# Inter-chunk state product: lower-chunk operands mirrored into the opposite partition half by SBUF-to-SBUF DMAs, with the two chunk halves merged into one matmul loop and the stores rescheduled

A Trainium2 kernel in raw Bass, reviewed for correctness before it was run.

## The reference

~~~python
import numpy as np
import jax
import jax.numpy as jnp
def _softmax(x, axis=-1):
    return jax.nn.softmax(x, axis=axis)
def _gelu(x):
    return jax.nn.gelu(x, approximate=True)
def _silu(x):
    return jax.nn.silu(x)
def _sigmoid(x):
    return jax.nn.sigmoid(x)
def _layernorm(x, axis=-1, eps=1e-05):
    m = jnp.mean(x, axis=axis, keepdims=True)
    v = jnp.var(x, axis=axis, keepdims=True)
    return (x - m) / jnp.sqrt(v + eps)
def _scatter_add(tgt, idx, src, axis=0):
    return tgt.at[idx].add(src)
def _segment_sum(src, seg, n):
    return jax.ops.segment_sum(src, seg, n)
kernel_name = 'mk_recurrent_d1_jaxref_r8_47ee75'
def setup_inputs(seed: int=0):
    np.random.seed(seed)
    _w = jnp.asarray
    def _L0_attn_setup():
        import jax, jax.numpy as jnp
        import numpy as np
        EPS = 1e-05
        CHUNK = 128
        def lightning_attn(q, k, v, ld, chunk=CHUNK):
            b, n, h, d = q.shape
            nc = n // chunk
            idx = jnp.arange(chunk)
            diff = idx[:, None] - idx[None, :]
            mask = diff >= 0
            D = jnp.exp(ld[:, None, None] * jnp.where(mask, diff, 0)) * mask
            q_decay = jnp.exp(ld[None, :] * (idx + 1)[:, None])
            k_decay = jnp.exp(ld[None, :] * (chunk - 1 - idx)[:, None])
            chunk_decay = jnp.exp(ld * chunk)
            qc = jnp.moveaxis(q.reshape(b, nc, chunk, h, d), 1, 0)
            kc = jnp.moveaxis(k.reshape(b, nc, chunk, h, d), 1, 0)
            vc = jnp.moveaxis(v.reshape(b, nc, chunk, h, d), 1, 0)
            def step(S, inp):
                qb, kb, vb = inp
                scores = jnp.einsum('bchd,bshd->bhcs', qb, kb) * D[None]
                o_intra = jnp.einsum('bhcs,bshd->bchd', scores, vb)
                o_inter = jnp.einsum('bchd,bhde->bche', qb, S) * q_decay[None, :, :, None]
                S_new = chunk_decay[None, :, None, None] * S + jnp.einsum('bshd,bshe->bhde', kb * k_decay[None, :, :, None], vb)
                return (S_new, o_intra + o_inter)
            S0 = jnp.zeros((b, h, d, d), dtype=q.dtype)
            S_final, oc = jax.lax.scan(step, S0, (qc, kc, vc))
            out = jnp.moveaxis(oc, 0, 1).reshape(b, n, h, d)
            return (out, S_final)
        def group_rmsnorm_fused_gate(o, gate, w, num_heads):
            b, n, d = o.shape
            hd = d // num_heads
            o = o * jax.nn.sigmoid(gate)
            og = o.reshape(b, n, num_heads, hd)
            og = og * jax.lax.rsqrt(jnp.mean(og * og, axis=-1, keepdims=True) + EPS)
            return og.reshape(b, n, d) * w
        key = jax.random.key(seed)
        ks = jax.random.split(key, 10)
        B, N, D, H = (2, 512, 256, 16)
        HD = D // H
        s = 1.0 / np.sqrt(D)
        x = jax.random.normal(ks[0], (B, N, D), dtype=jnp.float32)
        log_decay = -jax.random.uniform(ks[1], (H,), dtype=jnp.float32, minval=0.01, maxval=1.0)
        Wq = jax.random.normal(ks[2], (D, D), dtype=jnp.float32) * s
        Wk = jax.random.normal(ks[3], (D, D), dtype=jnp.float32) * s
        Wv = jax.random.normal(ks[4], (D, D), dtype=jnp.float32) * s
        Wo = jax.random.normal(ks[5], (D, D), dtype=jnp.float32) * s
        Wg1 = jax.random.normal(ks[6], (D, HD), dtype=jnp.float32) * s
        Wg2 = jax.random.normal(ks[7], (HD, D), dtype=jnp.float32) / np.sqrt(HD)
        norm_w = jnp.ones((D,), dtype=jnp.float32)
        return {'x': x, 'log_decay': log_decay, 'Wq': Wq, 'Wk': Wk, 'Wv': Wv, 'Wo': Wo, 'Wg1': Wg1, 'Wg2': Wg2, 'norm_w': norm_w}
    _L0_attn_in = _L0_attn_setup()
    def _L0_ffn_setup():
        import jax, jax.numpy as jnp
        import numpy as np
        FP8 = jnp.float8_e4m3fn
        key = jax.random.key(seed)
        k1, k2 = jax.random.split(key)
        input1 = jax.random.normal(k1, (2, 512, 256), dtype=jnp.float32)
        input2 = jax.random.normal(k2, (256, 256), dtype=jnp.float32)
        scale = jnp.array(0.5, dtype=jnp.float32)
        scale1 = jnp.array(0.5, dtype=jnp.float32)
        return {'input1': input1, 'input2': input2, 'scale': scale, 'scale1': scale1}
    _L0_ffn_in = _L0_ffn_setup()
    _d = {'L0_attn_x': _L0_attn_in['x'], 'L0_attn_log_decay': _L0_attn_in['log_decay'], 'L0_attn_Wq': _L0_attn_in['Wq'], 'L0_attn_Wk': _L0_attn_in['Wk'], 'L0_attn_Wv': _L0_attn_in['Wv'], 'L0_attn_Wo': _L0_attn_in['Wo'], 'L0_attn_Wg1': _L0_attn_in['Wg1'], 'L0_attn_Wg2': _L0_attn_in['Wg2'], 'L0_attn_norm_w': _L0_attn_in['norm_w'], 'L0_ffn_input2': _L0_ffn_in['input2'], 'L0_ffn_scale': _L0_ffn_in['scale'], 'L0_ffn_scale1': _L0_ffn_in['scale1']}
    _x0 = _d['L0_attn_x']
    _d['L0_attn_x'] = jax.random.normal(jax.random.fold_in(jax.random.key(seed), 1), (4, 512, 256), dtype=_x0.dtype)
    del _x0
    return _d
def reference(L0_attn_x, L0_attn_log_decay, L0_attn_Wq, L0_attn_Wk, L0_attn_Wv, L0_attn_Wo, L0_attn_Wg1, L0_attn_Wg2, L0_attn_norm_w, L0_ffn_input2, L0_ffn_scale, L0_ffn_scale1):
    def _L0_attn_ref(x, log_decay, Wq, Wk, Wv, Wo, Wg1, Wg2, norm_w):
        import jax, jax.numpy as jnp
        import numpy as np
        EPS = 1e-05
        CHUNK = 128
        def lightning_attn(q, k, v, ld, chunk=CHUNK):
            b, n, h, d = q.shape
            nc = n // chunk
            idx = jnp.arange(chunk)
            diff = idx[:, None] - idx[None, :]
            mask = diff >= 0
            D = jnp.exp(ld[:, None, None] * jnp.where(mask, diff, 0)) * mask
            q_decay = jnp.exp(ld[None, :] * (idx + 1)[:, None])
            k_decay = jnp.exp(ld[None, :] * (chunk - 1 - idx)[:, None])
            chunk_decay = jnp.exp(ld * chunk)
            qc = jnp.moveaxis(q.reshape(b, nc, chunk, h, d), 1, 0)
            kc = jnp.moveaxis(k.reshape(b, nc, chunk, h, d), 1, 0)
            vc = jnp.moveaxis(v.reshape(b, nc, chunk, h, d), 1, 0)
            def step(S, inp):
                qb, kb, vb = inp
                scores = jnp.einsum('bchd,bshd->bhcs', qb, kb) * D[None]
                o_intra = jnp.einsum('bhcs,bshd->bchd', scores, vb)
                o_inter = jnp.einsum('bchd,bhde->bche', qb, S) * q_decay[None, :, :, None]
                S_new = chunk_decay[None, :, None, None] * S + jnp.einsum('bshd,bshe->bhde', kb * k_decay[None, :, :, None], vb)
                return (S_new, o_intra + o_inter)
            S0 = jnp.zeros((b, h, d, d), dtype=q.dtype)
            S_final, oc = jax.lax.scan(step, S0, (qc, kc, vc))
            out = jnp.moveaxis(oc, 0, 1).reshape(b, n, h, d)
            return (out, S_final)
        def group_rmsnorm_fused_gate(o, gate, w, num_heads):
            b, n, d = o.shape
            hd = d // num_heads
            o = o * jax.nn.sigmoid(gate)
            og = o.reshape(b, n, num_heads, hd)
            og = og * jax.lax.rsqrt(jnp.mean(og * og, axis=-1, keepdims=True) + EPS)
            return og.reshape(b, n, d) * w
        b, n, d = x.shape
        H = log_decay.shape[0]
        hd = d // H
        q = jax.nn.silu(jnp.einsum('bnd,de->bne', x, Wq).reshape(b, n, H, hd))
        k = jax.nn.silu(jnp.einsum('bnd,de->bne', x, Wk).reshape(b, n, H, hd))
        v = jax.nn.silu(jnp.einsum('bnd,de->bne', x, Wv).reshape(b, n, H, hd))
        o, _ = lightning_attn(q, k, v, log_decay)
        o = o.reshape(b, n, d)
        gate = jnp.einsum('bnk,kd->bnd', jnp.einsum('bnd,dk->bnk', x, Wg1), Wg2)
        o = group_rmsnorm_fused_gate(o, gate, norm_w, H)
        return jnp.einsum('bnd,de->bne', o, Wo)
    def _L0_ffn_ref(input1, input2, scale, scale1):
        import jax, jax.numpy as jnp
        import numpy as np
        FP8 = jnp.float8_e4m3fn
        q1 = (input1 * scale).astype(FP8)
        q2 = (input2 * scale1).astype(FP8)
        d1 = q1.astype(jnp.float32) * (1.0 / scale)
        d2 = q2.astype(jnp.float32) * (1.0 / scale1)
        return jnp.einsum('bmk,kn->bmn', d1, d2)
    x = L0_attn_x
    xn = _layernorm(x, axis=-1)
    s = _L0_attn_ref(xn, L0_attn_log_decay, L0_attn_Wq, L0_attn_Wk, L0_attn_Wv, L0_attn_Wo, L0_attn_Wg1, L0_attn_Wg2, L0_attn_norm_w)
    g = _silu(_L0_ffn_ref(xn, L0_ffn_input2, L0_ffn_scale, L0_ffn_scale1))
    x = x + s * g
    return x
_drawn_inputs = setup_inputs
def setup_inputs(seed=0):
    import zlib
    import numpy as np
    out = dict(_drawn_inputs(seed))
    spreads = {'L0_attn_norm_w': (1.0, 0.2)}
    factors = {}
    for name, (base, spread) in spreads.items():
        noise = np.random.default_rng([zlib.crc32(name.encode()), seed]).standard_normal(out[name].shape)
        drawn = base * np.exp(spread * noise) if base else spread * noise
        out[name] = jnp.asarray(drawn.astype(out[name].dtype))
    for name, factor in factors.items():
        out[name] = (out[name] * factor).astype(out[name].dtype)
    return out
~~~

## The kernel before

This version passed the check below.

Parts that the change does not touch are left out, as marked.

~~~python
from contextlib import ExitStack
import concourse.bass as bass
from concourse import mybir
F32 = mybir.dt.float32
F32R = mybir.dt.float32r
BF16 = mybir.dt.bfloat16
I32 = mybir.dt.int32
ALU = mybir.AluOpType
ACT = mybir.ActivationFunctionType
AX_X = mybir.AxisListType.X
P = 128
EPS = 1e-5
def layer_kernel(nc, x, log_decay, Wq, Wk, Wv, Wo, Wg1, Wg2, norm_w, W2, scale, scale1, out):
    B, N, D = x.shape
    H = log_decay.shape[0]
    E = D // H
    NB = N // P
    KH = D // P
    HH = H // KH
    C = P // 2
    GR = Wg1.shape[1]
    S = 2
    T = S * P
    W = KH * T
    PAIRS = B // S
    STEPS = PAIRS * NB
    RS_STEPS = 11
    assert (P, NB, KH, HH, E, GR, PAIRS) == (128, 4, 2, 8, 16, 16, 2)
    E4_MIN = 2.0 ** -6
    E4_MAGIC = 1.5 * 2.0 ** 20
    E4_OVER = (2.0 ** 127) / 232.0
    with ExitStack() as ctx:
        def sb(name, shape, dt=F32):
            return ctx.enter_context(nc.sbuf_tensor(name, shape, dt))
        def sem(name):
            return ctx.enter_context(nc.semaphore(name))
# ... lines 37 to 92 left out
        neg_mean = sb("neg_mean", [P, S])
        rstd = sb("rstd", [P, 2, S])
        shift = sb("shift", [P, 2, S])
        xn = sb("xn", [P, 2, S, D])
        xT_hi = sb("xT_hi", [P, 2, KH, T], F32R)
        xT_lo = sb("xT_lo", [P, 2, KH, T], F32R)
        e4_y = sb("e4_y", [P, 2, W])
        e4_exp = sb("e4_exp", [P, W])
        e4_magic = sb("e4_magic", [P, 2, W])
        e4_sum = sb("e4_sum", [P, W])
        e4_q = sb("e4_q", [P, W], BF16)
        xqT = sb("xqT", [P, 2, KH, T], BF16)
        q_silu = sb("q_silu", [P, KH, T])
        q_par = sb("q_par", [P, 2, 2, KH, T])
        qd = sb("qd", [P, 2, KH, T])
        k_nat = sb("k_nat", [P, S, D])
        kd = sb("kd", [P, 2, S, D])
        kT = sb("kT", [P, 2, KH, T])
        v_par = sb("v_par", [P, 2, 2 * (W + E)])
        g1T = sb("g1T", [P, T], F32R)
        gate_tanh = sb("gate_tanh", [P, 2, 2, 4 * C])
        ffn_silu = sb("ffn_silu", [P, 3, S * D])
        probs = sb("probs", [P, 4, S, 4 * C])
        state_mid = sb("state_mid", [P, PAIRS, KH, S, C])
        state_end = sb("state_end", [P, PAIRS, KH, S, C])
        own_mid = sb("own_mid", [P, 2, KH, S, C])
        own_end = sb("own_end", [P, 2, PAIRS, KH, S, C])
        og = sb("og", [P, 2, 2, 4 * C])
        og_sq = sb("og_sq", [P, 2, 4 * C])
        og_rs = sb("og_rs", [P, C])
        rs_hi = sb("rs_hi", [P, C], F32R)
        rs_spread = sb("rs_spread", [P, 4, C], F32R)
        on = sb("on", [P, 2, KH, T])
        sg = sb("sg", [P, 2, S * D])
        y = sb("y", [P, 2, S, D])
        b_s = ctx.enter_context(nc.psum_tensor("b_s", [P, 1024], F32))
        b_o = ctx.enter_context(nc.psum_tensor("b_o", [P, 1024], F32))
        b_x = ctx.enter_context(nc.psum_tensor("b_x", [P, 512], F32))
        b_q = ctx.enter_context(nc.psum_tensor("b_q", [P, 512], F32))
        b_kv = ctx.enter_context(nc.psum_tensor("b_kv", [P, 1024], F32))
        b_k = b_kv[:, 0:512]
        b_v = b_kv[:, 512:1024]
        ps_score = [b_s[:, 0:512], b_s[:, 512:1024], b_o[:, 0:512], b_o[:, 512:1024]]
        ps_over = b_s[:, 0:W]
        ps_ffn = b_s[:, 0:512].rearrange("p (s n) -> p s n", s=S)
        ps_gate = b_s[:, 512:1024].rearrange("p (k t) -> p k t", k=KH)
        ps_o = b_o[:].rearrange("p (c z) -> p c z", c=2)[:, :, 0:256]
        ps_xT = b_x[:].rearrange("p (k t) -> p k t", k=KH)
        ps_sum, rs_var, rs_half, rs_err, rs_full, rs_pair = (b_x[:, m * C:m * C + C] for m in range(6))
        ps_rs = b_x[:].rearrange("p (k t) -> p k t", k=KH)
        ps_q = b_q[:].rearrange("p (k t) -> p k t", k=KH)
        ps_out = b_q[:].rearrange("p (s n) -> p s n", s=S)
        ps_ffn0 = b_q[:].rearrange("p (s n) -> p s n", s=S)
        ps_u = [b[:, 0:W // 2].rearrange("p (k s e) -> p k s e", k=KH, s=S) for b in (b_q, b_k)]
        ps_k = b_k[:].rearrange("p (s n) -> p s n", s=S)
# ... lines 148 to 200 left out
        s_over = sem("e4_over_ready")
        s_xqT = sem("xqT_ready")
        s_qps = sem("q_in_psum")
        s_q = sem("q_silu_ready")
        s_qpar = sem("q_par_ready")
        s_qd = sem("qd_ready")
        s_kps = sem("k_in_psum")
        s_k = sem("k_ready")
        s_kd = sem("kd_ready")
        s_kTps = sem("kT_in_psum")
        s_kT = sem("kT_ready")
        s_g1ps = sem("g1_in_psum")
        s_g1hi = sem("g1_hi_ready")
        s_g1lo = sem("g1_lo_ready")
        s_vps = sem("v_in_psum")
        s_v = sem("v_ready")
        s_gateps = sem("gate_in_psum")
        s_gate = sem("gate_tanh_ready")
        s_ffnps = sem("ffn_in_psum")
        s_ffn = sem("ffn_silu_ready")
        s_score = sem("scores_in_psum")
        s_probs = sem("probs_ready")
        s_u = sem("state_steps_in_psum")
        s_mid = sem("state_mid_ready")
        s_end = sem("state_end_ready")
        s_ownmid = sem("own_mid_ready")
        s_ownend = sem("own_end_ready")
        s_ops = sem("o_in_psum")
        s_og = sem("og_ready")
        s_sq = sem("og_sq_ready")
        s_sum = sem("head_sums_in_psum")
        s_rs = sem("og_rs_steps")
        s_spread = sem("rs_spread_ready")
        s_rsps = sem("rs_in_psum")
        s_on = sem("on_ready")
        s_outps = sem("out_in_psum")
        s_sg = sem("sg_ready")
        s_lastsg = sem("last_sg_ready")
        s_lasty = sem("last_y_ready")
        s_laststored = sem("last_y_stored")
        s_y = sem("y_ready")
        s_stored = [sem(f"y_stored_{n}") for n in range(2)]
        def need(eng, s, v):
            if v > 0:
                eng.wait_ge(s, v)
        def known(n):
            return 0 <= n < STEPS
        def pair(n):
            return n % PAIRS
        def pos(n):
            return n // PAIRS
        def x_tiles(n):
            first = S * NB * pair(n) + pos(n)
            return slice(first, first + NB + 1, NB)
        def mids(n):
            return n + 1
        def ends(n):
            return min(n + 1, STEPS - PAIRS)
        x_v = x.rearrange("b (c p) d -> p (b c) d", p=P)
        out_v = out.rearrange("b (c p) d -> p (b c) d", p=P)
        block = ctx.enter_context(nc.Block())
        @block.sync
        def _(sp):
            def load_w(n, w):
                sp.dma_start(w_f32[:, n], w.rearrange("(k p) n -> p k n", p=P)).then_inc(s_w[n], 16)
            sp.dma_start(x_sb[:, x_tiles(0), :], x_v[:, x_tiles(0), :]).then_inc(s_x[0], 16)
            sp.dma_start(ld_row[:], log_decay.unsqueeze(0).broadcast_to([P, H])).then_inc(s_ld, 16)
            load_w(0, Wq)
            load_w(1, Wk)
            sp.dma_start(scales[:, 0:1], scale.unsqueeze(0).broadcast_to([P, 1])).then_inc(s_scale[0], 16)
            sp.dma_start(x_sb[:, x_tiles(1), :], x_v[:, x_tiles(1), :]).then_inc(s_x[1], 16)
            load_w(2, Wv)
            sp.dma_start(wg1_f32[:], Wg1.rearrange("(k p) n -> p k n", p=P)).then_inc(s_wg1, 16)
            sp.wait_ge(s_pool, 13)
            for r in range(4):
                sp.dma_start(wg2_f32[32 * r:32 * r + GR, :], Wg2).then_inc(s_wg2, 16)
            sp.dma_start(scales[:, 1:2], scale1.unsqueeze(0).broadcast_to([P, 1])).then_inc(s_scale[1], 16)
            sp.dma_start(w2_f32[:], W2.rearrange("(k p) n -> p k n", p=P)).then_inc(s_w2, 16)
            for p in range(PAIRS):
                for s in range(S):
                    b = S * p + s
                    sp.dma_start(x_sb[:, b * NB + 1:b * NB + NB, :], x_v[:, b * NB + 1:b * NB + NB, :]).then_inc(s_x[2 + p], 16)
            sp.dma_start(wo_f32[:], Wo.rearrange("(k p) n -> p k n", p=P)).then_inc(s_wo, 16)
            for kk in range(KH):
                sp.dma_start(nw_col[:, kk:kk + 1], norm_w[kk * P:kk * P + P].unsqueeze(1)).then_inc(s_wo, 16)
            for n in range(STEPS - 1):
                sp.wait_ge(s_y, n + 1)
                sp.dma_start(out_v[:, x_tiles(n), :], y[:, n % 2]).then_inc(s_stored[n % 2], 16)
            last = x_tiles(STEPS - 1)
            for s in range(S):
                sp.wait_ge(s_lasty, s + 1)
                sp.dma_start(out_v[:, last.start + NB * s, :], y[:, (STEPS - 1) % 2, s]).then_inc(s_laststored, 16)
            sp.wait_ge(s_stored[0], 16 * (STEPS // 2))
            sp.wait_ge(s_stored[1], 16 * (STEPS // 2 - 1))
            sp.wait_ge(s_laststored, 16 * S)
        @block.gpsimd
        def _(pool):
            g = nc.gpsimd
            def norm_factors(n):
                u = n % 2
                pool.wait_ge(s_mv, n + 1)
                g.tensor_tensor(var_eps[:], mean_var[:, u, :, 1], eps_col[:], ALU.add).then_inc(s_ve, 1)
                g.tensor_tensor(neg_mean[:], mean_var[:, u, :, 0], minus_one[:], ALU.mult).then_inc(s_ve, 1)
                pool.wait_ge(s_ve, 3 * n + 1)
                need(pool, s_xn, n - 1)
                if n == 2:
                    pool.wait_ge(s_xnfirst, 1)
                g.tensor_tensor(rstd[:, u], var_eps[:], minus_half[:], ALU.pow).then_inc(s_ve, 1)
                pool.wait_ge(s_ve, 3 * n + 3)
                g.tensor_tensor(shift[:, u], neg_mean[:], rstd[:, u], ALU.mult).then_inc(s_shift, 1)
            def sum_y(n):
                pool.wait_ge(s_e4, n + 1)
                need(pool, s_e4q, n)
                g.tensor_tensor(e4_sum[:], e4_y[:, n % 2], e4_magic[:, n % 2], ALU.add).then_inc(s_e4sum, 1)
            def round_y(n):
                pool.wait_ge(s_e4sum, n + 1)
                need(pool, s_xqT, n)
                g.tensor_tensor(e4_q[:], e4_sum[:], e4_magic[:, n % 2], ALU.subtract).then_inc(s_e4q, 1)
            def decay_q(n):
                pool.wait_ge(s_q, n + 1)
                need(pool, s_ops, n - 1)
                g.tensor_tensor(qd[:, n % 2].rearrange("p k (s t) -> p k s t", s=S), q_silu[:].rearrange("p k (s t) -> p k s t", s=S),
                                q_decay[:].unsqueeze(2).broadcast_to([P, KH, S, P]), ALU.mult).then_inc(s_qd, 1)
            def decay_k(n):
                pool.wait_ge(s_k, n + 1)
                need(pool, s_u, n - 1)
                g.tensor_tensor(kd[:, n % 2].rearrange("p s (h e) -> p s h e", h=H), k_nat[:].rearrange("p s (h e) -> p s h e", h=H),
                                k_decay[:].unsqueeze(1).unsqueeze(3).broadcast_to([P, S, H, E]), ALU.mult).then_inc(s_kd, 1)
            def keep_own(dst, src):
                return g.tensor_tensor(dst.rearrange("p k s (h e) -> p (k s) h e", h=4), src.rearrange("p k s (h e) -> p (k s) h e", h=4),
                                       own_quad[:].unsqueeze(1).unsqueeze(3).broadcast_to([P, KH * S, 4, E]), ALU.mult)
            def own_state_mid(n):
                pool.wait_ge(s_mid, mids(n))
                need(pool, s_ops, n - 1)
                keep_own(own_mid[:, n % 2], state_mid[:, pair(n)]).then_inc(s_ownmid, 1)
            def own_state_end(n):
                if pos(n) == NB - 1:
                    return
                pool.wait_ge(s_end, ends(n))
                need(pool, s_ops, n - PAIRS + 1)
                keep_own(own_end[:, pos(n) % 2, pair(n)], state_end[:, pair(n)]).then_inc(s_ownend, 1)
            def add_x(n):
                pool.wait_ge(s_sg, n + 1)
                need(pool, s_stored[n % 2], 16 * (n // 2))
                g.tensor_tensor(y[:, n % 2], sg[:, n % 2].rearrange("p (s d) -> p s d", s=S), x_sb[:, x_tiles(n), :], ALU.add).then_inc(s_y, 1)
            g.iota(pos_row[:], pattern=[[0, 2], [1, C]], base=1, channel_multiplier=0, allow_small_or_imprecise_dtypes=True).then_inc(s_pool, 1)
            g.iota(lag[:], pattern=[[1, C]], base=0, channel_multiplier=-1, allow_small_or_imprecise_dtypes=True).then_inc(s_pool, 1)
            g.iota(pos_col64[:], pattern=[[0, 1]], base=2 * C - 1, channel_multiplier=-1, allow_small_or_imprecise_dtypes=True).then_inc(s_pool, 1)
            g.memset(minus_half[:], -0.5)
            g.memset(minus_one[:], -1.0)
# ... lines 351 to 411 left out
        def _(act):
# ... lines 413 to 429 left out
            def silu_q(n):
                act.wait_ge(s_qps, n + 1)
                need(act, s_qd, n)
                a.activation(q_silu[:], ps_q, ACT.Silu).then_inc(s_q, 1)
            def silu_q_parity(n):
# ... lines 435 to 443 left out
            def silu_k(n):
                act.wait_ge(s_kps, n + 1)
                need(act, s_kTps, n)
                need(act, s_kd, n)
                a.activation(k_nat[:], ps_k if n > 0 else ps_k0, ACT.Silu).then_inc(s_k, 1)
            def silu_v(n):
                act.wait_ge(s_vps, n + 1)
                need(act, s_ops, n - 1)
                dst = v_par[:, n % 2].rearrange("p (q c) -> p q c", q=2)[:, :, 0:W].rearrange("p q (a b e) -> p q a b e", a=H, b=2)[:, :, :, 0, :]
                src = b_v[:].rearrange("p (a b e) -> p b a e", a=H, b=2)
                a.activation(dst, src, ACT.Silu).then_inc(s_v, 1)
            def high_g1(n):
                act.wait_ge(s_g1ps, n + 1)
                need(act, s_gateps, n)
                a.activation(g1T[:], ps_g1T, ACT.Copy).then_inc(s_g1hi, 1)
            def gate(n):
# ... lines 460 to 462 left out
                src = ps_gate.rearrange("p k (s c t) -> p (k s) c t", s=S, c=2)
                a.activation(dst, src, ACT.Tanh, scale=0.5).then_inc(s_gate, 1)
            def silu_ffn(n):
                act.wait_ge(s_ffnps, 2 - n if n < 2 else n + 1)
                need(act, s_sg, n - 2)
                src = b_q[:] if n == 0 else ps_score[0] if n < STEPS - 1 else b_o[:, 0:512]
# ... lines 469 to 569 left out
        def _(dve):
            v = nc.vector
            def stats(n):
                dve.wait_ge(s_x[n] if n < PAIRS else s_x[2 + pair(n)], 16 if n < PAIRS else 32)
                tiles = x_tiles(n)
                for s in range(S):
# ... lines 576 to 605 left out
            def add_state_mid(n):
# ... lines 607 to 612 left out
                else:
                    dve.wait_ge(s_end, ends(n - PAIRS))
                    for half in range(KH):
                        st = v.scalar_tensor_tensor(out=state_mid[:, p, half], in0=state_end[:, p, half], scalar=chunk_decay[:, half:half + 1],
                                                    in1=u_ps[0][:, half], op0=ALU.mult, op1=ALU.add)
                    st.then_inc(s_mid, 1)
            def add_state_end(n):
                if pos(n) == NB - 1:
# ... lines 621 to 624 left out
                for half in range(KH):
                    st = v.scalar_tensor_tensor(out=state_end[:, p, half], in0=state_mid[:, p, half], scalar=chunk_decay[:, half:half + 1],
                                                in1=ps_u[1][:, half], op0=ALU.mult, op1=ALU.add)
                st.then_inc(s_end, 1)
            def gate_o(n):
                dve.wait_ge(s_ops, n + 1)
                dve.wait_ge(s_gate, n + 1)
                need(dve, s_sq, n)
# ... lines 633 to 635 left out
            def root_seed(n):
                dve.wait_ge(s_sum, n + 1)
                v.tensor_scalar(rs_var, ps_sum if n < STEPS - 1 else ps_sum_last, 2.0 / E, 4.0 * EPS, ALU.mult, ALU.add).then_inc(s_rs, 1)
                dve.wait_ge(s_rs, RS_STEPS * n + 1)
                v.tensor_scalar(og_rs[:].bitcast(I32), rs_var.bitcast(I32), -0.5, float(0x5F1FFFF9), ALU.mult, ALU.add).then_inc(s_rs, 1)
# ... lines 641 to 666 left out
            def head_norm(n):
# ... lines 668 to 670 left out
                v.tensor_tensor(on[:, n % 2].rearrange("p k (s c t) -> p (k s) c t", s=S, c=2), og[:, n % 2].rearrange("p c (z t) -> p z c t", z=KH * S),
                                (ps_rs_last2 if n == STEPS - 2 else ps_rs).rearrange("p k (s c t) -> p (k s) c t", s=S, c=2), ALU.mult).then_inc(s_on, 1)
            def product_last(s):
                n = STEPS - 1
# ... lines 675 to 677 left out
                cols = slice(s * D, s * D + D)
                v.tensor_tensor(sg[:, n % 2, cols], ps_last[s], ffn_silu[:, n % 3, cols], ALU.mult).then_inc(s_lastsg, 1)
            def add_x_last(s):
                n = STEPS - 1
# ... lines 682 to 684 left out
            def product(n):
                dve.wait_ge(s_outps, S * (n + 1))
                dve.wait_ge(s_ffn, max(n + 1, 2))
                need(dve, s_y, n - 1)
                v.tensor_tensor(sg[:, n % 2], b_q[:] if n < STEPS - 2 else b_o[:, 0:512], ffn_silu[:, n % 3], ALU.mult).then_inc(s_sg, 1)
            def low_w(n):
                dve.wait_ge(s_whi[n], 1)
# ... lines 692 to 829 left out
        def _(pe):
# ... lines 831 to 844 left out
            def project_q(n):
# ... lines 846 to 851 left out
                for part in (w_hi, w_lo):
                    for half in range(KH):
                        for kk in range(KH):
                            t.matmul(ps_q[:, half], part[:, 0, kk, half * P:half * P + P], xT_hi[:, u, kk],
                                     start=(part is w_hi and half == 0 and kk == 0), stop=False, skip_group_check=True)
                pe.wait_ge(s_xTlo, n + 1)
                for half in range(KH):
                    for kk in range(KH):
                        mm = t.matmul(ps_q[:, half], w_hi[:, 0, kk, half * P:half * P + P], xT_lo[:, u, kk],
                                      start=False, stop=(kk == KH - 1), skip_group_check=True)
                mm.then_inc(s_qps, 1)
            def project_nat(n, s, dst, w):
                u = n % 2
                tok = slice(s * P, s * P + P)
                for kk in range(KH):
                    t.matmul(dst[:, s], xT_hi[:, u, kk, tok], w_hi[:, w, kk], start=(s == 0 and kk == 0), stop=False, skip_group_check=True)
                    t.matmul(dst[:, s], xT_hi[:, u, kk, tok], w_lo[:, w, kk], start=False, stop=False, skip_group_check=True)
                for kk in range(KH):
                    mm = t.matmul(dst[:, s], xT_lo[:, u, kk, tok], w_hi[:, w, kk], start=False, stop=(kk == KH - 1), skip_group_check=True)
                return mm
            def project_k(n, s):
                if s == 0:
                    need(pe, s_kT, n)
                mm = project_nat(n, s, ps_k if n > 0 else ps_k0, 1)
                if s == S - 1:
                    mm.then_inc(s_kps, 1)
            def project_v(n, s):
                if s == 0 and n > 0:
                    pe.wait_ge(s_g1lo, n + 1 if n > 1 else 1)
                mm = project_nat(n, s, ps_v, 2)
                if s == S - 1:
                    mm.then_inc(s_vps, 1)
            def project_g1(n):
                u = n % 2
                pe.wait_ge(s_v, n if n > 1 else n + 1)
                if n == 2:
                    pe.wait_ge(s_dvec, 5)
                for kk in range(KH):
                    t.matmul(ps_g1T, wg1_a[:, kk], xT_hi[:, u, kk], start=(kk == 0), stop=False)
                for kk in range(KH):
                    mm = t.matmul(ps_g1T, wg1_b[:, kk], xT_lo[:, u, kk], start=False, stop=(kk == KH - 1))
                mm.then_inc(s_g1ps, 1)
            def gate(n):
# ... lines 895 to 897 left out
                for half in range(KH):
                    mm = t.matmul(ps_gate[:, half], wg2_stack[:, half * P:half * P + P], g1T[:], start=(half == 0), stop=True, skip_group_check=True)
                mm.then_inc(s_gateps, 1)
            def ffn(n):
                pe.wait_ge(s_xqT, n + 1)
                if n == 0:
                    pe.wait_ge(s_qpar, 4)
                    pe.wait_ge(s_end, 1)
                else:
                    pe.wait_ge(s_probs, 4 * n if n < STEPS - 1 else 4 * STEPS)
                    if n > 1:
                        pe.wait_ge(s_ffn, n)
                dst = ps_ffn0 if n == 0 else ps_ffn if n < STEPS - 1 else ps_ffn_last
                for s in range(S):
                    for kk in range(KH):
                        mm = t.matmul(dst[:, s], xqT[:, n % 2, kk, s * P:s * P + P], w2_fp8[:, kk],
                                      start=(s == 0 and kk == 0), stop=(kk == KH - 1), skip_group_check=True)
                mm.then_inc(s_ffnps, 1)
            def transpose_k(n):
                pe.wait_ge(s_k, n + 1)
                need(pe, s_end, min(n, STEPS - PAIRS))
                for s in range(S):
                    for kk in range(KH):
                        mm = t.transpose(ps_kT[:, kk, s * P:s * P + P], k_nat[:, s, kk * P:kk * P + P], ident[:])
                mm.then_inc(s_kTps, 1)
            def scores(n):
# ... lines 924 to 926 left out
                if n > 0:
                    pe.wait_ge(s_ffn, 1 if n == 1 else n + 1 if n < STEPS - 1 else n)
                    pe.wait_ge(s_gate, n + 1)
                    pe.wait_ge(s_og, n)
                for s in range(S):
                    for half in range(KH):
                        for c in range(2):
                            for r in range(4):
                                rows = slice(32 * r, 32 * r + 32)
                                tok = slice(s * P + c * C, s * P + c * C + C)
                                cols = slice((s * KH + half) * 2 * C, (s * KH + half + 1) * 2 * C)
                                mm = t.matmul(ps_score[r][c * C:c * C + C, cols], kT[rows, u, half, tok],
                                              q_par[rows, u, :, half, tok], start=True, stop=True, skip_group_check=True)
                mm.then_inc(s_score, 1)
            def state_steps(n):
                u = n % 2
                pe.wait_ge(s_kd, n + 1)
                pe.wait_ge(s_v, n + 1)
                pe.wait_ge(s_kT, n + 1)
                if known(n + 1):
                    pe.wait_ge(s_k, n + 2)
                    pe.wait_ge(s_qpar, 2 * (n + 2))
                else:
                    pe.wait_ge(s_on, n - 1)
                u_ps = ps_u if known(n + 1) else [ps_u_last]
                for half in range(KH):
                    for s in range(S):
                        for quad in range(2):
                            for c in range(2 if pos(n) < NB - 1 else 1):
                                rows = slice(c * C, c * C + C)
                                heads = v_par[rows, u].rearrange("p (q z) -> p q z", q=2)[:, :, 0:W].rearrange("p q (a z) -> p a q z", a=H)
                                first = s * HH + half * 4 + 2 * quad
                                mm = t.matmul(u_ps[c][C * quad:C * quad + C, half, s], kd[rows, u, s, half * P + C * quad:half * P + C * quad + C],
                                              heads[:, first:first + 2, :, 0:E], start=True, stop=True, skip_group_check=True)
                mm.then_inc(s_u, 1)
            def from_state(n, c):
                u = n % 2
                last = n == STEPS - 1
                dst = ps_o_last if last else ps_o
                if c == 0 and pos(n) == 0:
                    return
                pe.wait_ge(s_qd, n + 1)
                if c == 0:
                    pe.wait_ge(s_ownend, ends(n - PAIRS))
                else:
                    pe.wait_ge(s_ownmid, n + 1)
                for half in range(KH):
                    for s in range(S):
                        for quad in range(2):
                            rows = slice(C * quad, C * quad + C)
                            st = own_end[rows, (pos(n) - 1) % 2, pair(n), half, s] if c == 0 else own_mid[rows, u, half, s]
                            z = (half * S + s) * C
                            t.matmul(dst[rows, c, z:z + C], st, qd[rows, u, half, s * P + c * C:s * P + c * C + C],
                                     start=(last and half == 0 and s == 0), stop=False, skip_group_check=True)
            def from_chunk(n, half, s):
                u = n % 2
                last = n == STEPS - 1
                dst = ps_o_last if last else ps_o
                if half == 0 and s == 0:
                    pe.wait_ge(s_probs, 4 * (n + 1))
                    pe.wait_ge(s_v, n + 1)
                for par in range(2):
                    for r in range(4):
                        for c in range(2):
                            rows = slice(c * C, c * C + C)
                            z = (half * S + s) * C
                            i = (half * 2 + par) * C
                            blk = par * W + (s * HH + half * 4 + r) * 2 * E
                            mm = t.matmul(dst[32 * r:32 * r + 32, c, z:z + C], v_par[rows, u, blk:blk + 2 * E],
                                          probs[rows, r, s, i:i + C],
                                          start=(half == 0 and s == 0 and par == 0 and not last),
                                          stop=(par == 1), skip_group_check=True)
                if half == KH - 1 and s == S - 1:
                    mm.then_inc(s_ops, 1)
            def head_sums(n):
                pe.wait_ge(s_sq, n + 1)
                if n < STEPS - 1:
                    pe.wait_ge(s_y4, min(n + 3, STEPS))
                    need(pe, s_on, n)
                    if n == STEPS - 2:
                        pe.wait_ge(s_mid, STEPS)
                else:
                    pe.wait_ge(s_probs, 4 * STEPS)
                dst = ps_sum if n < STEPS - 1 else ps_sum_last
                for half in range(KH):
                    for s in range(S):
                        for c in range(2):
                            j = 2 * s + c
                            z = (half * S + s) * C
                            mm = t.matmul(dst[32 * j:32 * j + 32], head_sum[:, half, 0:32], og_sq[:, c, z:z + C],
                                          start=(half == 0), stop=(half == KH - 1), skip_group_check=True)
                mm.then_inc(s_sum, 1)
            def spread_rs(n):
                pe.wait_ge(s_spread, n + 1)
                dst = ps_rs_last2 if n == STEPS - 2 else ps_rs
                for half in range(KH):
                    mm = t.matmul(dst[:, half], head_spread[:, half], rs_spread[:].rearrange("p j t -> p (j t)"),
                                  start=(half == 0), stop=True, skip_group_check=True)
                mm.then_inc(s_rsps, 1)
            def project_o(n, s):
                if s == 0:
                    pe.wait_ge(s_on, n + 1)
                    if known(n + 2):
                        pe.wait_ge(s_mid, mids(n + 1))
                        pe.wait_ge(s_end, ends(n + 1))
                    elif n == STEPS - 2:
                        pe.wait_ge(s_ffn, STEPS)
                dst = ps_out[:, s] if n < STEPS - 2 else ps_out_last2[:, s] if n < STEPS - 1 else ps_last[s]
                for kk in range(KH):
                    mm = t.matmul(dst, on[:, n % 2, kk, s * P:s * P + P], wo_scaled[:, kk], start=(kk == 0 and (s == 0 or n == STEPS - 1)),
                                  stop=(kk == KH - 1), skip_group_check=True)
                mm.then_inc(s_outps, 1)
            def keep_warm(count, dst):
                for _ in range(count):
                    t.matmul(dst[:, 0:P], ident[:], ident[:], start=True, stop=True)
            pe.wait_ge(s_pool, 6)
            keep_warm(12, ps_score[1])
# ... lines 1044 to 1048 left out
            for part in (w_hi, w_lo):
                for half in range(KH):
                    for kk in range(KH):
                        t.matmul(ps_kT[:, half], part[:, 1, kk, half * P:half * P + P], xT_hi[:, 0, kk],
                                 start=(part is w_hi and half == 0 and kk == 0), stop=False, skip_group_check=True)
            for half in range(KH):
                for kk in range(KH):
                    mm = t.matmul(ps_kT[:, half], w_hi[:, 1, kk, half * P:half * P + P], xT_lo[:, 0, kk],
                                  start=False, stop=(kk == KH - 1), skip_group_check=True)
            mm.then_inc(s_kTps, 1)
            project_k(0, 0)
            project_k(0, 1)
            scores(0)
            pe.wait_ge(s_wlo, 3)
            pe.wait_ge(s_k, 1)
            project_v(0, 0)
            project_v(0, 1)
            transpose_x(1)
            pe.wait_ge(s_g1w, 3)
            project_g1(0)
            project_q(1)
            project_k(1, 0)
            project_k(1, 1)
            project_v(1, 0)
            project_v(1, 1)
            state_steps(0)
            pe.wait_ge(s_g2w, 2)
            gate(0)
            project_g1(1)
            from_chunk(0, 0, 0)
            from_chunk(0, 0, 1)
            transpose_k(1)
            gate(1)
            transpose_x(2)
            from_chunk(0, 1, 0)
            from_state(0, 1)
            pe.wait_ge(s_w2q, 6)
            ffn(1)
            from_chunk(0, 1, 1)
            ffn(0)
            pe.wait_ge(s_hsum, 1)
            for half in range(KH):
                mm = t.transpose(ps_spread[:, half], head_sum[:, half], ident[:])
            mm.then_inc(s_pec, 1)
            for n in range(1, STEPS - 1):
                scores(n)
                head_sums(n - 1)
                project_q(n + 1)
                project_g1(n + 1)
                project_k(n + 1, 0)
                project_k(n + 1, 1)
                project_v(n + 1, 0)
                project_v(n + 1, 1)
                spread_rs(n - 1)
                state_steps(n)
                gate(n + 1)
                from_chunk(n, 0, 0)
                if known(n + 2):
                    transpose_x(n + 2)
                from_chunk(n, 0, 1)
                transpose_k(n + 1)
                if n == 1:
                    pe.wait_ge(s_woready, 2)
                project_o(n - 1, 0)
                from_chunk(n, 1, 0)
                from_state(n, 0)
                from_state(n, 1)
                if known(n + 2):
                    ffn(n + 1)
                from_chunk(n, 1, 1)
                if not known(n + 2):
                    state_steps(n + 1)
                project_o(n - 1, 1)
            n = STEPS - 1
            scores(n)
            from_state(n, 0)
            head_sums(n - 1)
            from_state(n, 1)
            pe.wait_ge(s_sg, n - 1)
            keep_warm(2, b_q)
            from_chunk(n, 0, 0)
            from_chunk(n, 0, 1)
            from_chunk(n, 1, 0)
            from_chunk(n, 1, 1)
            ffn(n)
            keep_warm(2, b_q)
            head_sums(n)
            spread_rs(n - 1)
            keep_warm(6, b_q)
            project_o(n - 1, 0)
            spread_rs(n)
            project_o(n - 1, 1)
            for s in range(S):
                project_o(n, s)
_INS = ['L0_attn_x', 'L0_attn_log_decay', 'L0_attn_Wq', 'L0_attn_Wk', 'L0_attn_Wv', 'L0_attn_Wo', 'L0_attn_Wg1',
        'L0_attn_Wg2', 'L0_attn_norm_w', 'L0_ffn_input2', 'L0_ffn_scale', 'L0_ffn_scale1']
_OUTS = [((4, 512, 256), 'float32')]
def kernel(**inputs):
    import numpy as _np
    import concourse.bacc as _bacc
    from concourse import mybir as _mybir
    from concourse.bass_utils import run_bass_kernel_spmd as _run
    nc = _bacc.Bacc("TRN2", target_bir_lowering=False, num_devices=1)
    arrays, args = {}, []
    for name in _INS:
# ... lines 1154 to 1157 left out
        args.append(nc.dram_tensor(f"in_{name}_dram", a.shape, _mybir.dt.from_np(a.dtype), kind="ExternalInput").ap())
    for i, (shape, dtype) in enumerate(_OUTS):
        dt = _mybir.dt.from_np(_np.dtype(dtype))
        args.append(nc.dram_tensor(f"out_{i}_dram", shape, dt, kind="ExternalOutput").ap())
    layer_kernel(nc, *args)
    r = _run(nc, [arrays], core_ids=[0])
    return r.results[0]["out_0_dram"]
~~~

## The change

The state contribution to the output used 64-row matmuls in which both chunk halves occupied the same two diagonal tiles of the PE array. The change copies the masked end state and the first 64 decayed queries of each step into the opposite 64 partitions. Lower-chunk matmuls then use the off-diagonal tiles and can run beside the upper-chunk ones. The sync engine issues these copies between the output stores, counted on `s_owncross` and `s_qdcross`, and a single `from_state(n)` interleaves both chunk halves.

~~~diff
--- before.py
+++ after.py
@@ -116,8 +116,10 @@
         state_mid = sb("state_mid", [P, PAIRS, KH, S, C])
         state_end = sb("state_end", [P, PAIRS, KH, S, C])
         own_mid = sb("own_mid", [P, 2, KH, S, C])
         own_end = sb("own_end", [P, 2, PAIRS, KH, S, C])
+        own_cross = sb("own_cross", [P, 2, PAIRS, KH, S, C])
+        qd_cross = sb("qd_cross", [P, 2, KH, S, C])
         og = sb("og", [P, 2, 2, 4 * C])
         og_sq = sb("og_sq", [P, 2, 4 * C])
         og_rs = sb("og_rs", [P, C])
         rs_hi = sb("rs_hi", [P, C], F32R)
@@ -224,8 +226,10 @@
         s_mid = sem("state_mid_ready")
         s_end = sem("state_end_ready")
         s_ownmid = sem("own_mid_ready")
         s_ownend = sem("own_end_ready")
+        s_owncross = sem("own_cross_loaded")
+        s_qdcross = sem("qd_cross_loaded")
         s_ops = sem("o_in_psum")
         s_og = sem("og_ready")
         s_sq = sem("og_sq_ready")
         s_sum = sem("head_sums_in_psum")
@@ -282,11 +286,34 @@
                     sp.dma_start(x_sb[:, b * NB + 1:b * NB + NB, :], x_v[:, b * NB + 1:b * NB + NB, :]).then_inc(s_x[2 + p], 16)
             sp.dma_start(wo_f32[:], Wo.rearrange("(k p) n -> p k n", p=P)).then_inc(s_wo, 16)
             for kk in range(KH):
                 sp.dma_start(nw_col[:, kk:kk + 1], norm_w[kk * P:kk * P + P].unsqueeze(1)).then_inc(s_wo, 16)
-            for n in range(STEPS - 1):
+            def cross_q(n):
+                sp.wait_ge(s_qd, n + 1)
+                need(sp, s_ops, n - 1)
+                for quad in range(2):
+                    sp.dma_start(qd_cross[C - C * quad:P - C * quad, n % 2],
+                                 qd[C * quad:C * quad + C, n % 2].rearrange("p k (s t) -> p k s t", s=S)[:, :, :, 0:C]).then_inc(s_qdcross, 16)
+            def cross_state(n):
+                sp.wait_ge(s_ownend, ends(n))
+                need(sp, s_ops, n - 1)
+                for quad in range(2):
+                    sp.dma_start(own_cross[C - C * quad:P - C * quad, pos(n) % 2, pair(n)],
+                                 own_end[C * quad:C * quad + C, pos(n) % 2, pair(n)]).then_inc(s_owncross, 16)
+            def store(n):
                 sp.wait_ge(s_y, n + 1)
                 sp.dma_start(out_v[:, x_tiles(n), :], y[:, n % 2]).then_inc(s_stored[n % 2], 16)
+            for n in range(STEPS - 1):
+                if n >= PAIRS:
+                    cross_q(n)
+                if n > 2:
+                    store(n - 3)
+                if n < STEPS - PAIRS:
+                    cross_state(n)
+            cross_q(STEPS - 1)
+            store(STEPS - 4)
+            store(STEPS - 3)
+            store(STEPS - 2)
             last = x_tiles(STEPS - 1)
             for s in range(S):
                 sp.wait_ge(s_lasty, s + 1)
                 sp.dma_start(out_v[:, last.start + NB * s, :], y[:, (STEPS - 1) % 2, s]).then_inc(s_laststored, 16)
@@ -958,27 +985,29 @@
                                 first = s * HH + half * 4 + 2 * quad
                                 mm = t.matmul(u_ps[c][C * quad:C * quad + C, half, s], kd[rows, u, s, half * P + C * quad:half * P + C * quad + C],
                                               heads[:, first:first + 2, :, 0:E], start=True, stop=True, skip_group_check=True)
                 mm.then_inc(s_u, 1)
-            def from_state(n, c):
+            def from_state(n):
                 u = n % 2
                 last = n == STEPS - 1
                 dst = ps_o_last if last else ps_o
-                if c == 0 and pos(n) == 0:
-                    return
-                pe.wait_ge(s_qd, n + 1)
-                if c == 0:
-                    pe.wait_ge(s_ownend, ends(n - PAIRS))
+                pe.wait_ge(s_ownmid, n + 1)
+                if pos(n) > 0:
+                    pe.wait_ge(s_owncross, 32 * (n - PAIRS + 1))
+                    pe.wait_ge(s_qdcross, 32 * (n - PAIRS + 1))
                 else:
-                    pe.wait_ge(s_ownmid, n + 1)
+                    pe.wait_ge(s_qd, n + 1)
                 for half in range(KH):
                     for s in range(S):
-                        for quad in range(2):
-                            rows = slice(C * quad, C * quad + C)
-                            st = own_end[rows, (pos(n) - 1) % 2, pair(n), half, s] if c == 0 else own_mid[rows, u, half, s]
-                            z = (half * S + s) * C
-                            t.matmul(dst[rows, c, z:z + C], st, qd[rows, u, half, s * P + c * C:s * P + c * C + C],
-                                     start=(last and half == 0 and s == 0), stop=False, skip_group_check=True)
+                        z = (half * S + s) * C
+                        for c in (1, 0) if pos(n) > 0 else (1,):
+                            for quad in range(2):
+                                cols = slice(C * quad, C * quad + C)
+                                rows = cols if c == 1 else slice(C - C * quad, P - C * quad)
+                                st = own_cross[rows, (pos(n) - 1) % 2, pair(n), half, s] if c == 0 else own_mid[rows, u, half, s]
+                                qs = qd_cross[rows, u, half, s] if c == 0 else qd[rows, u, half, s * P + C:s * P + P]
+                                t.matmul(dst[cols, c, z:z + C], st, qs, start=(last and half == 0 and s == 0), stop=False,
+                                         skip_group_check=True)
             def from_chunk(n, half, s):
                 u = n % 2
                 last = n == STEPS - 1
                 dst = ps_o_last if last else ps_o
@@ -1080,9 +1109,9 @@
             transpose_k(1)
             gate(1)
             transpose_x(2)
             from_chunk(0, 1, 0)
-            from_state(0, 1)
+            from_state(0)
             pe.wait_ge(s_w2q, 6)
             ffn(1)
             from_chunk(0, 1, 1)
             ffn(0)
@@ -1110,21 +1139,19 @@
                 if n == 1:
                     pe.wait_ge(s_woready, 2)
                 project_o(n - 1, 0)
                 from_chunk(n, 1, 0)
-                from_state(n, 0)
-                from_state(n, 1)
+                from_state(n)
                 if known(n + 2):
                     ffn(n + 1)
                 from_chunk(n, 1, 1)
                 if not known(n + 2):
                     state_steps(n + 1)
                 project_o(n - 1, 1)
             n = STEPS - 1
             scores(n)
-            from_state(n, 0)
             head_sums(n - 1)
-            from_state(n, 1)
+            from_state(n)
             pe.wait_ge(s_sg, n - 1)
             keep_warm(2, b_q)
             from_chunk(n, 0, 0)
             from_chunk(n, 0, 1)
~~~

## The check

The check is the build for the chip, then a run in the instruction-level simulator with its race detector on. The run must end, and the outputs must be finite and agree with the reference within bounds. The ways it can end:

A. it passes
B. a data race: two accesses to the same memory (SBUF, PSUM or DRAM) that nothing orders, a PSUM bank conflict among them
C. a semaphore race: a wait that different increments can meet, or an increment or clear that is not ordered with a wait and can change what the wait sees
D. deadlock or hang: instructions wait on each other for ever, whether the build finds the cycle, the simulator stops, or the run times out
E. NaN or inf turns up in an output or on the way
F. wrong values: finite, but they differ from the reference by more than the check allows
G. a read of memory that was never written or still holds another tile's data, or an access out of bounds
H. the build refuses the kernel: no space, an operand or instruction that the hardware rules do not allow, or a check of the builder such as low-precision accumulation
I. the chip stops the program with an error

## The review, before the run

Constants: STEPS=8, PAIRS=2, NB=4, C=64. Left-out lines limit what can be proved about Pool's program order.

**Semaphore counts (riskiest).** Each `cross_state(n)` (n=0..5) issues two DMAs on `s_owncross`, 32 per step and 192 in all. Each `cross_q(n)` (n=2..7) does the same on `s_qdcross`. PE waits for `32 * (n - PAIRS + 1)` on both: 32 at n=2, 192 at n=7. The totals agree and no wait is unreachable.

What a mid-stream value means is another matter. Take `from_state(2)`, which waits `s_owncross >= 32` and means both copies of `cross_state(0)`. By program order SP next issues `cross_state(1)`, gated only by `s_ownend >= 2`; its `need(sp, s_ops, 0)` emits nothing. `s_ownend` 2 follows from `state_steps(1)`, in PE iteration 1, long before `from_state(2)`. `cross_state(2)` needs `s_ownend >= 3` and `s_ops >= 1`, also reachable before that wait.

No instruction waits on `s_owncross` before `from_state(2)`. Four to six DMAs may therefore be outstanding on one semaphore while PE waits for 32. One copy of `cross_state(0)` plus one of `cross_state(1)` also gives 32, with half of `own_cross` for pair 0 not landed. The Trainium skill's DMA page warns of this: one queue gives no completion order, and DMAs in flight sharing a semaphore can fill each other's count.

`s_qdcross` looks the same. `cross_q(3)` waits `s_qd >= 4` and `s_ops >= 2`. `project_q(3)` runs before `from_state(2)` in iteration 2, so the visible waits do not hold `cross_q(3)` behind PE's wait for 32.

The earlier code avoids this pattern. Stores alternate over `s_stored[n % 2]`, with `add_x` holding back the next store of that parity. Input loads use `s_x[n]`, `s_w[n]`, `s_scale[0]` and `s_scale[1]`. The visible multi-DMA wait, 32 on `s_x[2 + pair(n)]`, covers every DMA on its semaphore.

**Buffer reuse.** If the counts meant what they intend:
- `own_cross` slot of n was last read by `from_state(n-2)`; `need(sp, s_ops, n - 1)` covers it.
- `qd_cross[:, n % 2]` was last read at n-2; the same wait covers it.
- `own_end` and `qd` are now read by DMA. Pool's waits on `s_ops` reach back through PE's cross waits to the matching copies. This reasoning also rests on the ambiguous counts.
- The dropped direct `s_qd` wait for pos>0 is carried by SP's wait and the DMA's completion.

**Deadlock.** `store(n-2)` now follows `cross_q(n+1)` and `cross_state(n)`, and `add_x(n)` needs `store(n-2)`. `add_x(n)` already required `project_o(n, 1)`, which follows `from_state(n+1)` and so `decay_q(n+1)`. `own_state_end(n)` must precede `add_x(n)` on Pool; this is likely but its order is hidden. `ends(n)` stops at 6, matching six `own_state_end` increments.

**PSUM.** For `ps_o`, c selects separate banks of `b_o`. The off-diagonal c=0 tiles write bank 0 while c=1 writes bank 1. The last step sets `start` once per c and quad at half=0, s=0. The old code did too with c=0 complete before c=1 started, so `ps_o_last` must already keep c apart.

**Layout.** Quad 0 copies partitions 0–63 to 64–127 and quad 1 the reverse. The c=0 `rows` select that mirrored half for both operands, while `cols` keeps the output place. `(pos(n) - 1) % 2` matches the writer's `pos(n) % 2`. Tokens 0:C and C:P are right. Both buffers are fully written before use.

**Space and numerics.** The new buffers take 4 KiB and 2 KiB per partition. The products are the same fp32 products; only the order of separate accumulations moves.

Least trusted: the single cumulative semaphores `s_owncross` and `s_qdcross`, first at `pe.wait_ge(s_owncross, 32 * (n - PAIRS + 1))` with n=2.

A 0.12, B 0.08, C 0.73, D 0.03, E 0.005, F 0.01, G 0.01, H 0.01, I 0.005.

Forecast: C.

## The result

The version failed with a semaphore race.

~~~text
SemaphoreRace: PE (I-2142) waits for semaphore $176 own_cross_loaded >= 32, which can be met by SP (I-75) (incremented it to 16), SP (I-76) (incremented it to 32) and also by SP (I-86) (incremented it to 80), SP (I-87) (incremented it to 96): on hardware the wait may pass after either.
~~~

## The repair

A later version passed the same check. Against the failing version:

~~~diff
--- before.py
+++ after.py
@@ -221,20 +221,20 @@
         s_ffnps = sem("ffn_in_psum")
         s_ffn = sem("ffn_silu_ready")
         s_score = sem("scores_in_psum")
         s_probs = sem("probs_ready")
         s_u = sem("state_steps_in_psum")
         s_mid = sem("state_mid_ready")
         s_end = sem("state_end_ready")
         s_ownmid = sem("own_mid_ready")
         s_ownend = sem("own_end_ready")
-        s_owncross = sem("own_cross_loaded")
-        s_qdcross = sem("qd_cross_loaded")
+        s_owncross = [[sem(f"own_cross_loaded_{p}_{n}") for n in range(2)] for p in range(PAIRS)]
+        s_qdcross = [sem(f"qd_cross_loaded_{n}") for n in range(2)]
         s_ops = sem("o_in_psum")
         s_og = sem("og_ready")
         s_sq = sem("og_sq_ready")
         s_sum = sem("head_sums_in_psum")
         s_rs = sem("og_rs_steps")
         s_spread = sem("rs_spread_ready")
         s_rsps = sem("rs_in_psum")
         s_on = sem("on_ready")
         s_outps = sem("out_in_psum")
@@ -286,25 +286,25 @@
                     sp.dma_start(x_sb[:, b * NB + 1:b * NB + NB, :], x_v[:, b * NB + 1:b * NB + NB, :]).then_inc(s_x[2 + p], 16)
             sp.dma_start(wo_f32[:], Wo.rearrange("(k p) n -> p k n", p=P)).then_inc(s_wo, 16)
             for kk in range(KH):
                 sp.dma_start(nw_col[:, kk:kk + 1], norm_w[kk * P:kk * P + P].unsqueeze(1)).then_inc(s_wo, 16)
             def cross_q(n):
                 sp.wait_ge(s_qd, n + 1)
                 need(sp, s_ops, n - 1)
                 for quad in range(2):
                     sp.dma_start(qd_cross[C - C * quad:P - C * quad, n % 2],
-                                 qd[C * quad:C * quad + C, n % 2].rearrange("p k (s t) -> p k s t", s=S)[:, :, :, 0:C]).then_inc(s_qdcross, 16)
+                                 qd[C * quad:C * quad + C, n % 2].rearrange("p k (s t) -> p k s t", s=S)[:, :, :, 0:C]).then_inc(s_qdcross[n % 2], 16)
             def cross_state(n):
                 sp.wait_ge(s_ownend, ends(n))
                 need(sp, s_ops, n - 1)
                 for quad in range(2):
                     sp.dma_start(own_cross[C - C * quad:P - C * quad, pos(n) % 2, pair(n)],
-                                 own_end[C * quad:C * quad + C, pos(n) % 2, pair(n)]).then_inc(s_owncross, 16)
+                                 own_end[C * quad:C * quad + C, pos(n) % 2, pair(n)]).then_inc(s_owncross[pair(n)][pos(n) % 2], 16)
             def store(n):
                 sp.wait_ge(s_y, n + 1)
                 sp.dma_start(out_v[:, x_tiles(n), :], y[:, n % 2]).then_inc(s_stored[n % 2], 16)
             for n in range(STEPS - 1):
                 if n >= PAIRS:
                     cross_q(n)
                 if n > 2:
                     store(n - 3)
                 if n < STEPS - PAIRS:
@@ -986,20 +986,21 @@
                                 mm = t.matmul(u_ps[c][C * quad:C * quad + C, half, s], kd[rows, u, s, half * P + C * quad:half * P + C * quad + C],
                                               heads[:, first:first + 2, :, 0:E], start=True, stop=True, skip_group_check=True)
                 mm.then_inc(s_u, 1)
             def from_state(n):
                 u = n % 2
                 last = n == STEPS - 1
                 dst = ps_o_last if last else ps_o
                 pe.wait_ge(s_ownmid, n + 1)
                 if pos(n) > 0:
-                    pe.wait_ge(s_owncross, 32 * (n - PAIRS + 1))
-                    pe.wait_ge(s_qdcross, 32 * (n - PAIRS + 1))
+                    pe.wait_ge(s_owncross[pair(n)][(pos(n) - 1) % 2], 32 * ((pos(n) + 1) // 2))
+                    pe.wait_ge(s_qdcross[u], 32 * (n // 2))
+                    pe.wait_ge(s_qd, n + 1)
                 else:
                     pe.wait_ge(s_qd, n + 1)
                 for half in range(KH):
                     for s in range(S):
                         z = (half * S + s) * C
                         for c in (1, 0) if pos(n) > 0 else (1,):
                             for quad in range(2):
                                 cols = slice(C * quad, C * quad + C)
                                 rows = cols if c == 1 else slice(C - C * quad, P - C * quad)
~~~

## Why

The fault is that every copy into `own_cross` counts on one semaphore, while the waits treat its value as "the first so many copies have landed". In `cross_state` both DMAs end in `.then_inc(s_owncross, 16)`. In `from_state` the tensor engine executes `pe.wait_ge(s_owncross, 32 * (n - PAIRS + 1))`.

A target of 32 occurs only at n=2, so the failing wait is the one in `from_state(2)`. It is meant to say that both copies of `cross_state(0)` are in place. Those are the increments to 16 and 32 in the message, SP (I-75) and (I-76).

The other two follow by counting. Six increments of 16 make 96, so 80 and 96 are the fifth and sixth DMAs, the two of `cross_state(2)`. The numbers agree if each wait and each DMA takes one:
- I-77 is the wait of `cross_state(1)`, whose `need(sp, s_ops, 0)` emits nothing; I-78 and I-79 are its DMAs.
- I-80 to I-83 are the two waits and two DMAs of `cross_q(2)`.
- I-84 and I-85 are the waits of `cross_state(2)`; I-86 and I-87 are its DMAs.

Nothing holds I-86 and I-87 behind the tensor engine's wait. `cross_state(2)` needs `s_ownend` at 3 and `s_ops` at 1. The third `s_ownend` increment depends on `state_steps(2)`, which the tensor engine issues before `from_state(2)` in the same trip. `s_ops` reaches 1 in the preamble. None of SP's waits up to that point requires an earlier copy to have finished.

So up to six DMAs on `s_owncross` can be outstanding, and 32 can be made from the wrong ones. `cross_state(3)` needs `s_ops` at 2 and the fourth `s_ownend`, which depends on `state_steps(3)`, so it comes after the wait.

The repair gives each buffer slot its own semaphore: `s_owncross` per pair and position parity, `s_qdcross` per step parity. `from_state(2)` now waits for 32 on `s_owncross[0][0]`. The next user of that semaphore is `cross_state(4)`, held by `need(sp, s_ops, n - 1)` until `s_ops` is 3. That increment sits in `from_chunk(2, 1, 1)`, after the wait in tensor-engine order.

For pair 0 the waits are:
- 32 on `[0][0]` at n=2;
- 32 on `[0][1]` at n=4;
- 64 on `[0][0]` at n=6.

Each target is the sum of all increments that can have been issued by then. The same holds for `s_qdcross[u]`: `cross_q(n + 2)` needs `s_ops` at n + 1. This is a cure, since the wait now implies that both copies landed.

The `s_qdcross` lines had the same weakness, because `cross_q(3)` waits for `s_qd` at 4 and `s_ops` at 2, and by the waits shown both can be reached before `from_state(2)` waits. The message does not name it, and no run shows it alone.

The added `pe.wait_ge(s_qd, n + 1)` for pos > 0 plays no part in the reported race. It orders the direct reads of `qd` by the c=1 matmuls, which SP's own `s_qd` wait already carried. A repaired version without it was not run.

The evidence does not settle why the message omits the copies of `cross_state(1)`, at 48 and 64. By the code they too could help meet the wait.

## On a chip

It could do harm on a chip: the wait may pass while part of `own_cross` has not landed, and the c=0 matmuls would multiply stale or never-written bytes, giving wrong values without an error. This rests on the Trainium skill's DMA page, which says that two DMAs in flight on one semaphore can fill each other's count and reports partitions read stale on trn2 in such a program. How often it would happen here is not shown; `cross_state(0)` can be issued well before `from_state(2)`.

## The review in hindsight

The review was right about both the letter and the place. The deciding step was to ask what a mid-stream value means after the totals had balanced: "Each `cross_state(n)` (n=0..5) issues two DMAs on `s_owncross`, 32 per step and 192 in all" was followed by "What a mid-stream value means is another matter". It then checked which later copies SP could issue before `from_state(2)`, and found that those of `cross_state(1)` and `cross_state(2)` were not held back.

Its worked example mixed copies of `cross_state(0)` and `cross_state(1)`, while the message names those of `cross_state(2)`. The review had covered these as well: "`cross_state(2)` needs `s_ownend >= 3` and `s_ops >= 1`, also reachable before that wait."

It named `s_qdcross` as equally exposed. The repair splits that semaphore too, though no run isolates it.

## What to carry to other kernels

When a change adds DMAs that count up on one semaphore, balancing the totals is not enough. For each wait, list every DMA on that semaphore that can be issued before the wait passes, and require the target to equal the sum of all their increments, unless each DMA left out of the target is issued only after its engine has waited for all the counted ones to finish. If neither holds, give each buffer slot its own semaphore and make the next DMA on it wait for the slot's reader, as the repaired version does. Issuing the DMAs from one engine in order does not replace this.
